# A change to a kernel

A Trainium2 kernel in raw Bass. Each change is traced through the code before it is run; then its result is given, and at the end why.

## The inputs

From the reference program:

~~~python
kernel_name = 'mk_seq_postln_d1_jaxref_r4_79ec0b'
_drawn_inputs = setup_inputs
def setup_inputs(seed: int=0):
    np.random.seed(seed)
    _w = jnp.asarray
    def _L0_attn_setup():
        import jax, jax.numpy as jnp
        import numpy as np
        H = 16
        DK = 128
        DV = 128
        M = 64
        EPS = 1e-05
        CLAMP = 32.0
        ROPE_BASE = 10000.0
        def _rope(x, cos, sin):
            x1, x2 = jnp.split(x, 2, axis=-1)
            return jnp.concatenate([x1 * cos - x2 * sin, x2 * cos + x1 * sin], axis=-1)
        key = jax.random.key(seed)
        ks = jax.random.split(key, 9)
        B, T, D = (1, 512, 512)
        sc = 0.02
        return {'hidden_states': jax.random.normal(ks[0], (B, T, D), jnp.float32), 'Wq': jax.random.normal(ks[1], (H * DK, D), jnp.float32) * sc, 'Wk': jax.random.normal(ks[2], (H * DK, D), jnp.float32) * sc, 'Wv': jax.random.normal(ks[3], (H * DV, D), jnp.float32) * sc, 'Wg': jax.random.normal(ks[4], (H * DV, D), jnp.float32) * sc, 'Wo': jax.random.normal(ks[5], (D, H * DV), jnp.float32) * sc, 'Ws1': jax.random.normal(ks[6], (16, D), jnp.float32) * sc, 'Ws2': jax.random.normal(ks[7], (H * M, 16), jnp.float32) * sc, 'bs2': jnp.zeros((H * M,), jnp.float32), 'g_norm_weight': jnp.ones((DV,), jnp.float32)}
    _L0_attn_in = _L0_attn_setup()
    def _L0_ffn_setup():
        import jax, jax.numpy as jnp
        import numpy as np
        key = jax.random.key(seed)
        k1, k2, k3, k4 = jax.random.split(key, 4)
        B, S, D_IN, D_OUT = (4, 1024, 512, 512)
        x = jax.random.normal(k1, (B, S, D_IN), dtype=jnp.float32)
        weight = jax.random.normal(k2, (D_OUT, D_IN), dtype=jnp.float32) * 0.02
        scale_weight = jax.random.uniform(k3, (D_OUT,), dtype=jnp.float32, minval=0.5, maxval=1.5)
        bias = jax.random.normal(k4, (D_OUT,), dtype=jnp.float32) * 0.02
        return {'x': x, 'weight': weight, 'scale_weight': scale_weight, 'bias': bias}
    _L0_ffn_in = _L0_ffn_setup()
    _d = {'L0_attn_hidden_states': _L0_attn_in['hidden_states'], 'L0_attn_Wq': _L0_attn_in['Wq'], 'L0_attn_Wk': _L0_attn_in['Wk'], 'L0_attn_Wv': _L0_attn_in['Wv'], 'L0_attn_Wg': _L0_attn_in['Wg'], 'L0_attn_Wo': _L0_attn_in['Wo'], 'L0_attn_Ws1': _L0_attn_in['Ws1'], 'L0_attn_Ws2': _L0_attn_in['Ws2'], 'L0_attn_bs2': _L0_attn_in['bs2'], 'L0_attn_g_norm_weight': _L0_attn_in['g_norm_weight'], 'L0_ffn_weight': _L0_ffn_in['weight'], 'L0_ffn_scale_weight': _L0_ffn_in['scale_weight'], 'L0_ffn_bias': _L0_ffn_in['bias']}
    _x0 = _d['L0_attn_hidden_states']
    _d['L0_attn_hidden_states'] = jax.random.normal(jax.random.fold_in(jax.random.key(seed), 1), (4, 512, 512), dtype=_x0.dtype)
    del _x0
    return _d
def setup_inputs(seed=0):
    import zlib
    import numpy as np
    out = dict(_drawn_inputs(seed))
    spreads = {'L0_attn_bs2': (0.0, 0.8), 'L0_attn_g_norm_weight': (1.0, 0.2)}
    factors = {'L0_attn_Wq': 8.0,
     'L0_attn_Wk': 8.0,
     'L0_attn_Ws1': 8.0,
     'L0_attn_Ws2': 8.0,
     'L0_ffn_bias': 3.39}
    for name, (base, spread) in spreads.items():
        noise = np.random.default_rng([zlib.crc32(name.encode()), seed]).standard_normal(out[name].shape)
        drawn = base * np.exp(spread * noise) if base else spread * noise
        out[name] = jnp.asarray(drawn.astype(out[name].dtype))
    for name, factor in factors.items():
        out[name] = (out[name] * factor).astype(out[name].dtype)
    return out
~~~

## The kernel

This version passes the check below. Parts that the changes do not touch are left out, as marked.

~~~python
from contextlib import ExitStack
import concourse.bass as bass
from concourse import mybir
P = 128
BATCH, T, D = 4, 512, 512
HEADS, DK, DV, M = 16, 128, 128, 64
RANK = 16
HG = 4
GROUPS = HEADS // HG
CB = T // P
CHUNKS = BATCH * CB
STEPS = GROUPS * CHUNKS
KT = D // P
F = HG * DK
H = HG * M
CLAMP, EPS = 32.0, 1e-5
SCALE = DK ** -0.5
WQ, WK, WV, WG, WO = range(5)
# ... lines 19 to 30 left out
def gated_slot_attention_block(nc, hs_cols, hs_rows, w_groups, ws1, small_in, ffn_w, ffn_scale, ffn_bias, out):
    with ExitStack() as ctx:
# ... lines 33 to 41 left out
        wo_hi, wo_lo = sb("wo_hi", HG * D, F32R), sb("wo_lo", HG * D, F32R)
        w_raw = [sb(f"w_raw{s}", KT * F) for s in range(2)]
        ws2_part = sb("ws2_part", HEADS * M, F32R)
        wf_hi, wf_lo = w_hi[WQ], w_lo[WQ]
# ... lines 46 to 48 left out
        minus_half = sb("minus_half", HG)
# ... lines 50 to 53 left out
        u_all = sb("u_all", CHUNKS * P, F32R)
        masked, o_sq, kT = [sb(n, F)[:, :] for n in ("masked", "o_sq", "kT")]
        gate = [sb(f"gate{s}", F)[:, :] for s in range(2)]
        kv = [sb(f"kv{s}", 2 * F)[:, :] for s in range(2)]
        prob, okT, s_clip = [sb(n, H)[:, :] for n in ("prob", "okT", "s_clip")]
        es = [sb(f"es{s}", H)[:, :] for s in range(2)]
# ... lines 60 to 62 left out
        qT = [sb(f"qT{s}", HG * 2 * P) for s in range(2)]
        rope_a, rope_b = sb("rope_a", F), sb("rope_b", F)
        esT = sb("esT", H)
        enzT = sb("enzT", H)
        cumsT = [sb(f"cumsT{s}", H) for s in range(2)]
        ok_max, p_sum, sum_sq = sb("ok_max", HG), sb("p_sum", HG), sb("sum_sq", HG)
        eps_sum, var, rms = sb("eps_sum", HG), sb("var", HG), sb("rms", HG)
        pT, states, s1 = sb("pT", H), sb("states", 2 * H), sb("s1", H)
        o_gated = sb("o_gated", F)
        oT = sb("oT", 2 * F, F32R)
        oT_hi, oT_lo = oT[:, 0:F], oT[:, F:2 * F]
        ws2_low = oT
        part = [sb(f"part{s}", D) for s in range(2)]
        bank_qv, bank_kg, bank_t, bank_a, bank_c, bank_e = [
            bank(n) for n in ("bank_qv", "bank_kg", "bank_t", "bank_a", "bank_c", "bank_e")]
        s1_acc = bank_e[:, H:2 * H]
# ... lines 79 to 85 stand in the diff
            start = 512 * (h % 2) + P * (h // 2)
            return bank_wo[:, start:start + P]
        def o_of(h):
            start = 512 * (h % 2) + H + P * (h // 2)
            return bank_wo[:, start:start + P]
        def okT_of(h):
            rows, at = slice(64 * (h % 2), 64 * (h % 2) + 64), H + P * (h // 2)
            return bank_wo[rows, at:at + P]
        def paired(bank_half):
            return bank_wo[:, :].rearrange("p (e k r x) -> p e k r x", e=2, k=2, x=P)[:, :, bank_half, :, :]
        def by_parity(ap):
            return ap.rearrange("p (r e x) -> p e r x", e=2, x=P)
# ... lines 98 to 102 left out
        x1_bias, y_row, z = [[t[:, :] for t in four] for four in (
            (qT[0][:, 0:D], kv[0][:, 0:D], kv[1][:, 0:D], qT[0][:, D:2 * D]), (kT, kv[0][:, D:2 * D], kv[1][:, D:2 * D], o_sq), (gate[0], gate[1], masked, rope_a))]
        banks_T, banks_ffn = (bank_c, bank_e, bank_a, bank_s), (bank_qv, bank_kg, bank_t, bank_o)
# ... lines 106 to 115 left out
        first_hi_made, first_lo_made = sem("first_hi_made"), sem("first_lo_made")
# ... lines 117 to 119 left out
        halves_set, ones_set, ws2_made = sem("halves_set"), sem("ones_set"), sem("ws2_made")
# ... lines 121 to 123 left out
        w_hi_made, w_lo_made, wk_lo_made, wo_hi_made, wo_lo_made = [
            sem(n) for n in ("w_hi_made", "w_lo_made", "wk_lo_made", "wo_hi_made", "wo_lo_made")]
        q_mm, k_mm, v_mm, g_mm, s_mm, out_mm = [sem(n) for n in ("q_mm", "k_mm", "v_mm", "g_mm", "s_mm", "out_mm")]
        a_mm, okT_mm, w2_mm, o_mm, states_mm, esT_mm = [
            sem(n) for n in ("a_mm", "okT_mm", "w2_mm", "o_mm", "states_mm", "esT_mm")]
        kT_mm, pT_mm, ok_mm, oT_mm, s1_mm = [sem(n) for n in ("kT_mm", "pT_mm", "ok_mm", "oT_mm", "s1_mm")]
        s1_made, k_states_made = sem("s1_made"), sem("k_states_made")
        q_turned, q_summed, k_turned, k_summed = [sem(n) for n in ("q_turned", "q_summed", "k_turned", "k_summed")]
        kT_made, v_made, states_made, a_masked, w2_masked = [
            sem(n) for n in ("kT_made", "v_made", "states_made", "a_masked", "w2_masked")]
        th_made, gate_made, s_clipped, es_made, esT_made, cumsT_made = [
            sem(n) for n in ("th_made", "gate_made", "s_clipped", "es_made", "esT_made", "cumsT_made")]
        ok_scaled, ok_maxed, ok_shifted, prob_made, prob_summed, pT_made = [
            sem(n) for n in ("ok_scaled", "ok_maxed", "ok_shifted", "prob_made", "prob_summed", "pT_made")]
        o_squared, sq_summed, eps_scaled, var_made, rms_made, o_gated_made, o_norm_made = [
            sem(n) for n in ("o_squared", "sq_summed", "eps_scaled", "var_made", "rms_made", "o_gated_made",
# ... lines 140 to 149 left out
        biased_made, x1T_mm, x1T_hi_made, x1T_lo_made, ffn_mm, y_made = [
            sem(n) for n in ("biased_made", "x1T_mm", "x1T_hi_made", "x1T_lo_made", "ffn_mm", "y_made")]
# ... lines 152 to 156 left out
        def carried(u, c):
            return u * (CB - 1) + (c + 1)
        def all_steps_in_line(body):
            for u in range(GROUPS * BATCH):
                g, b = divmod(u, BATCH)
                last = b == BATCH - 1
                changes = last and g < GROUPS - 1
# ... lines 164 to 168 left out
        def next_raw_in(m, g):
            return g * 6 + (5 if m == WK else 6) if SLOT[m] == 0 else g * 2 + (1 if m == WQ else 2)
# ... lines 171 to 188 left out
        def has_low_rank(i):
            return i % 2 == 1 and i + 3 <= CHUNKS
# ... lines 191 to 194 left out
        def per_head(ap, n=HG):
            return ap.rearrange("p (h x) -> p h x", h=n)
# ... lines 197 to 200 left out
        def last_phase(eng, lag_max, tick, begin=LAST, before=LAST, after={}):
# ... lines 202 to 212 left out
        def kv_of(slot, which):
            return kv[slot].rearrange("p (h e x) -> p h e x", e=2, x=P)[:, :, which, :]
# ... lines 215 to 218 left out
        def _(sp):
            def load_hs(slot, chunk):
                sp.dma_start(hs_raw[slot][:, :], hs_cols[chunk]).then_inc(hs_in[slot], 16)
            def load_x(slot, row):
                sp.dma_start(part[slot][:, :], row).then_inc(part_in[slot], 16)
            def load_w(m, g):
                sp.dma_start(w_raw[SLOT[m]][:, :], w_groups[g, m]).then_inc(w_in[SLOT[m]], 16)
            def w_split(hi, lo):
                sp.wait_ge(w_hi_made, hi)
                sp.wait_ge(w_lo_made, lo)
            def load_first(m, k):
                sp.dma_start(first_raw[m][k], w_groups[0, m][:, first_cols(k)]).then_inc(first_in[m][k], 16)
            sp.dma_start(hs_first[:, :], hs_cols[0]).then_inc(first_hs_in, 16)
# ... lines 232 to 234 left out
            for k in range(KT):
                load_first(WK, k)
            sp.dma_start(small[:, 0:TABLE_COLS], small_in[:, 0:TABLE_COLS]).then_inc(const_in, 16)
            sp.dma_start(ws1_raw[:, :], ws1).then_inc(ws1_in, 16)
            for k in range(KT):
                load_first(WV, k)
            sp.dma_start(small[:, TABLE_COLS:], small_in[:, TABLE_COLS:]).then_inc(ws2_in, 16)
            for k in range(KT):
                load_first(WG, k)
            load_hs(0, 2)
            sp.wait_ge(q_mm, 2)
            sp.wait_ge(u_mm, 2)
            sp.wait_ge(hs_lo_made, 2)
            load_hs(1, 3)
            sp.wait_ge(k_mm, 1)
            sp.wait_ge(first_lo_made, KT * WK + KT)
            load_w(WO, 0)
            sp.wait_ge(g_mm, 1)
            def load_row(j, s):
                sp.dma_start(x_row[s], x_dram[j + (1 + STEPS)]).then_inc(x_in[s], 16)
            def row_free(j):
                sp.wait_ge(norm_sems[FIRST][ROWS], j + (1 - LAST))
            def step(u, g, b, c, last, left):
                if left == CB - 1:
                    sp.dma_start(w_raw[1][:, :], ffn_w).then_inc(w_in[1], 16)
                    sp.dma_start(scale_row[:, :], ffn_scale.partition_broadcast(P)).then_inc(scale_in, 16)
                if left == 1:
                    sp.wait_ge(wf_hi_made, 1)
                    sp.wait_ge(wf_lo_made, 1)
                    for j in range(LAST):
                        load_row(j, j)
                if not left:
                    sp.wait_ge(k_summed, STEPS)
                    sp.dma_start(bias_row[:, :], ffn_bias.partition_broadcast(P)).then_inc(bias_in, 16)
                i = done(u, c)
                if i + 4 <= STEPS:
                    sp.wait_ge(hs_hi_made, i + 2)
                    sp.wait_ge(hs_lo_made, i + 2)
# ... lines 273 to 281 stand in the diff
                    if last:
                        load_w(WK, g + 1)
                    else:
                        load_w(WO, g)
                if c == 2 and last:
                    w_split(g * 4 + 1, g * 3 + 1)
                    load_w(WV, g + 1)
                stores = parts_of((c + 1) % 2, u * (CB // 2) + (c + 1) // 2)
                if stores > 0:
                    sp.wait_ge(stored[(c + 1) % 2], stores * 16)
                row = u * CB + c
                load_x((c + 1) % 2, hs_rows[row] if row < CHUNKS else x_dram[row + 1])
# ... lines 294 to 299 stand in the diff
            all_steps_in_line(step)
            for j in range(LAST, 2 * LAST):
                row_free(j)
                load_row(j, j % LAST)
            sp.wait_ge(part_made, STEPS)
            sp.dma_start(x_dram[STEPS + CHUNKS], part[0][:, :]).then_inc(stored[0], 16)
            for s in range(2):
                sp.wait_ge(stored[s], 16 * LOOP_STORES[s])
            with sp.Fori(2, CHUNKS // LAST) as r:
# ... lines 309 to 311 left out
            for s in range(LAST):
                sp.wait_ge(z_out[s], 16 * CHUNKS // LAST)
        @block.gpsimd
        def _(pool):
            pool.memset(minus_half[:, :], -0.5).then_inc(halves_set, 1)
            pool.memset(ones[:, :], 1.0).then_inc(ones_set, 1)
            def hs_split(j, counted=1):
                pool.wait_ge(hs_hi_made, j)
                pool.tensor_tensor(in_pair(hs_lo, j), tiles_of(hs_raw[(j - 1) % 2][:, :]),
                                   in_pair(hs_hi, j).bitcast(F32), ALU.subtract).then_inc(hs_lo_made, counted)
            def q_sum(n):
                pair, half = half_of(n)
                pool.wait_ge(q_turned, n)
                pool.tensor_tensor(qT[pair % 2][:, F * half:F * half + F], rope_a[:, :], rope_b[:, :], ALU.add
                                   ).then_inc(q_summed, 1)
            def k_sum(slot, n):
                pool.wait_ge(k_turned, n)
                pool.tensor_tensor(kv_of(slot, 0), per_head(rope_a[:, :]), per_head(rope_b[:, :]), ALU.add).then_inc(k_summed, 1)
            hs_split(2, 2)
# ... lines 331 to 333 left out
            hs_split(3)
            hs_split(4)
            def tick(t, s):
                j, slot, there = staged(t, s, 2)
                if there:
                    pool.wait_ge(norm_sems[FIRST][ROWS], j + 1)
                    pool.tensor_tensor(x1_bias[slot], x1[slot], bias_row[:, :], ALU.add).then_inc(biased_made, 1)
                for which, lag in ((FIRST, 0), (SECOND, 4)):
                    j, slot, there = staged(t, s, lag)
                    if there:
                        var_eps, rstd = norms[which][VAR_EPS][slot], norms[which][RSTD][slot]
                        pool.wait_ge(norm_sems[which][VAR_EPS], j + 1)
                        pool.tensor_tensor(rstd[:, :], var_eps[:, :], minus_half[:, 0:1], ALU.pow
                                           ).then_inc(norm_sems[which][RSTD], 1)
# ... lines 348 to 354 left out
            def step(u, g, b, c, last, left):
# ... lines 356 to 362 left out
                if left:
# ... lines 364 to 366 left out
                    if last and c == 2:
                        pool.wait_ge(w_hi_made, g * 4 + 2)
                        pool.tensor_tensor(w_lo[WK][:, :], w_raw[SLOT[WK]][:, :], w_hi[WK][:, :].bitcast(F32),
                                           ALU.subtract).then_inc(wk_lo_made, 1)
# ... lines 371 to 381 left out
        def _(act):
            def copy(dst, src, scale=1.0):
                return act.activation(dst, src, ACT.Copy, scale=scale)
            def u_hi(n, chunks=1):
                act.wait_ge(u_mm, n)
                if n > chunks:
                    act.wait_ge(u_made, n - chunks)
                cols = slice(0, P * chunks)
                act.activation(u_rounded[:, cols], u_acc[:, cols], ACT.Identity, bias=one_row
                               ).then_inc(u_hi_made, chunks)
                copy(u_scaled[:, cols], u_acc[:, cols], u_of_own).then_inc(u_hi_made, chunks)
            def ws2_hi(a, b):
                copy(ws2_low[:, a:b], ws2_raw[:, a:b]).then_inc(ws2_made, 1)
                copy(ws2_raw[:, a:b], ws2_raw[:, a:b], w_of_own).then_inc(ws2_made, 1)
# ... lines 396 to 399 left out
            def w_split(m, loads):
                act.wait_ge(w_in[SLOT[m]], 16 * loads)
                copy(w_hi[m][:, :], w_raw[SLOT[m]][:, :]).then_inc(w_hi_made, 1)
            def hs_split(j, counted=1):
                act.wait_ge(hs_in[(j - 1) % 2], hs_loaded(j))
                copy(in_pair(hs_hi, j), tiles_of(hs_raw[(j - 1) % 2][:, :])).then_inc(hs_hi_made, counted)
            def exp_s(slot, n):
                act.wait_ge(s_clipped, n)
                act.activation(es[slot][:, :], s_clip[:, :], ACT.Exp).then_inc(es_made, 1)
            def from_bank(dst, src, wait, n, made):
                act.wait_ge(wait, n)
                copy(dst, src).then_inc(made, 1)
            for k in (1, 3):
                act.dma_start(first_raw[WQ][k], w_groups[0, WQ][:, first_cols(k)]).then_inc(first_in[WQ][k], 16)
# ... lines 414 to 429 left out
            from_bank(kv_of(0, 1), per_head(bank_qv[:, :]), v_mm, 1, v_made)
            hs_split(4)
            act.wait_ge(g_mm, 1)
            act.activation(gate[0][:, :], bank_kg[:, :], ACT.Tanh, scale=0.5).then_inc(th_made, 1)
            from_bank(esT[:, :], esT_acc, esT_mm, 1, esT_made)
            from_bank(kT[:, :], bank_t[:, :], kT_mm, 1, kT_made)
            ws2_hi(H, GROUPS * H)
            def rows(which, j, slot, src, dst):
                neg_mean, rstd, shift = [norms[which][k][slot] for k in (NEG_MEAN, RSTD, SHIFT)]
                act.wait_ge(norm_sems[which][RSTD], j + 1)
                act.activation(shift[:, :], neg_mean[:, :], ACT.Copy, scale=rstd[:, 0:1]
                               ).then_inc(norm_sems[which][SHIFT], 1)
                act.wait_ge(norm_sems[which][SHIFT], j + 1)
                act.activation(dst, src, ACT.Identity, bias=shift[:, 0:1], scale=rstd[:, 0:1]
# ... lines 444 to 447 left out
            def tick(t, s, turn=True):
                j, slot, there = staged(t, s, 1)
                if there and turn:
                    turned_x1(j, slot)
                j, slot, there = staged(t, s, 0)
                if there:
                    rows(FIRST, j, slot, x_row[slot], x1[slot])
                j, slot, there = staged(t, s, 4)
                if there:
                    if not isinstance(j, int) or j >= LAST:
                        act.wait_ge(z_out[slot], (j - slot) * (16 // LAST))
                    rows(SECOND, j, slot, y_row[slot], z[slot])
                    act.wait_ge(norm_sems[SECOND][ROWS], j + 1)
                    act.dma_start(out[j], z[slot]).then_inc(z_out[slot], 16)
            def step(u, g, b, c, last, left):
                i, n = done(u, c), done(u, c, 1)
                if last and c == 3:
                    act.wait_ge(w_in[SLOT[WV]], 16 * next_raw_in(WV, g))
                    for half, made in enumerate((wv_half_made, w_hi_made)):
                        cols = slice(KT * F // 2 * half, KT * F // 2 * (half + 1))
                        copy(w_hi[WV][:, cols], w_raw[SLOT[WV]][:, cols]).then_inc(made, 1)
                if c % 2 and i + 4 <= STEPS:
# ... lines 470 to 486 stand in the diff
                    copy(wf_hi[:, :], w_raw[1][:, :]).then_inc(wf_hi_made, 1)
                act.wait_ge(ok_shifted, i)
# ... lines 489 to 499 stand in the diff
                    act.wait_ge(w_in[0], wo_in(g, b) * 16)
# ... lines 501 to 521 stand in the diff
            from_bank(oT_hi, bank_o[:, :], oT_mm, STEPS, oT_hi_made)
            tick(4, 0, turn=False)
            last_phase(act, 4, tick, begin=5, before=2 * LAST)
        @block.vector
        def _(dve):
            def minus_hi(dst, src, hi):
                return dve.tensor_tensor(dst, src, hi.bitcast(F32), ALU.subtract)
            def u_lo(n, chunks=1):
                dve.wait_ge(u_hi_made, 2 * n)
                cols = slice(0, P * chunks)
                dve.scalar_tensor_tensor(u_all[:, P * (n - chunks):P * n], u_rounded[:, cols].bitcast(F32), u_of_hi,
                                         u_scaled[:, cols], ALU.mult, ALU.add).then_inc(u_made, chunks)
            def ws2_lo(a, b, n):
                dve.wait_ge(ws2_made, n)
                dve.scalar_tensor_tensor(ws2_part[:, a:b], ws2_low[:, a:b].bitcast(F32), w_of_hi,
                                         ws2_raw[:, a:b], ALU.mult, ALU.add).then_inc(ws2_made, 1)
            def first_lo(m, begin=0, end=KT):
                for k in range(begin, end):
                    dve.wait_ge(first_hi_made, KT * m + k + 1)
                    minus_hi(w_lo[m][:, first_cols(k)], first_raw[m][k], w_hi[m][:, first_cols(k)]
                             ).then_inc(first_lo_made, 1)
            def rotate(chunk, bank_in, turned, n):
                halves = "p (r x) -> p r x"
                x = bank_in[:, :].rearrange(halves, x=DK // 2)
                dve.tensor_tensor(rope_a[:, :].rearrange(halves, x=DK // 2), x,
                                  over_heads(cos_t[:, 64 * chunk:64 * chunk + 64], 2 * HG), ALU.mult)
                sins = sin_t[:, 128 * chunk:128 * chunk + 128]
                for half in range(2):
                    x = bank_in[:, :].rearrange("p (h e x) -> p h e x", e=2, x=DK // 2)[:, :, 1 - half, :]
                    y = rope_b[:, :].rearrange("p (h e x) -> p h e x", e=2, x=DK // 2)[:, :, half, :]
                    last = dve.tensor_tensor(y, x, over_heads(sins[:, 64 * half:64 * half + 64]), ALU.mult)
                last.then_inc(turned, 1)
            def rotate_q(n, bank_in):
                pair, _ = half_of(n)
                at = slice(2 * P * (pair % 2), 2 * P * (pair % 2) + 2 * P)
                dve.wait_ge(q_mm, n)
# ... lines 558 to 560 left out
                for to, off in ((slice(0, 64), slice(64, P)), (slice(64, P), slice(0, 64))):
                    last = dve.tensor_tensor(rope_b[to, :].rearrange(two_heads, h=2),
                                             bank_in[off, :].rearrange(two_heads, h=2),
                                             sin_q[to, at].unsqueeze(1).broadcast_to([64, 2, 2 * P]), ALU.mult)
                last.then_inc(q_turned, 1)
            def rotate_k(chunk, n):
                dve.wait_ge(k_mm, n)
                if n + 1 <= STEPS:
                    dve.wait_ge(q_summed, n + 1)
                else:
                    dve.wait_ge(k_summed, n - 1)
                rotate(chunk, bank_kg, k_turned, n)
            def w_split(m, n):
                dve.wait_ge(w_hi_made, n)
                minus_hi(w_lo[m][:, :], w_raw[SLOT[m]][:, :], w_hi[m][:, :]).then_inc(w_lo_made, 1)
            def wv_split_half(g, half):
                m = WV
                if half:
                    dve.wait_ge(w_hi_made, g * 4 + 3)
                else:
                    dve.wait_ge(wv_half_made, g + 1)
                cols = slice(KT * F // 2 * half, KT * F // 2 * (half + 1))
                part_made = minus_hi(w_lo[m][:, cols], w_raw[SLOT[m]][:, cols], w_hi[m][:, cols])
                if half:
                    part_made.then_inc(w_lo_made, 1)
# ... lines 586 to 588 left out
            def clip(n):
                dve.wait_ge(s_mm, n)
                dve.tensor_scalar(s_clip[:, :], slots_acc, CLAMP, -CLAMP, ALU.min, ALU.max).then_inc(s_clipped, 1)
            def make_gate(slot, n):
                dve.wait_ge(th_made, n)
                dve.scalar_tensor_tensor(gate[slot][:, :], gate[slot][:, :], 1.0, bank_kg[:, :], ALU.add, ALU.mult
                                         ).then_inc(gate_made, 1)
            def make_enz(slot, n, first):
                dve.wait_ge(esT_made, n)
# ... lines 598 to 657 left out
            def tick(t, s, split=True):
                first, second, middle = [staged(t, s, lag) for lag in (0, 4, 2)]
                if first[2]:
                    j, slot, _ = first
                    dve.wait_ge(x_in[slot], (j - slot) * (16 // LAST) + 16)
                    stats(FIRST, slot, x_row[slot])
                if second[2]:
                    j, slot, _ = second
                    dve.wait_ge(ffn_mm, j + 1)
                    dve.wait_ge(biased_made, j + 1)
                    dve.tensor_tensor(y_row[slot], banks_ffn[slot][:, :], x1_bias[slot], ALU.add).then_inc(y_made, 1)
                    dve.wait_ge(y_made, j + 1)
                    stats(SECOND, slot, y_row[slot])
                if first[2]:
                    dve.wait_ge(norm_sems[FIRST][STATS], first[0] + 1)
                if second[2]:
                    dve.wait_ge(norm_sems[SECOND][STATS], second[0] + 1)
                if middle[2] and split:
                    j, slot, _ = middle
                    x1T_split(j, slot)
                for which, (j, slot, there) in ((FIRST, first), (SECOND, second)):
                    if there:
                        mean_var(which, slot)
                for which, (j, slot, there) in ((FIRST, first), (SECOND, second)):
                    if there:
                        norm_factors(which, j, slot)
            def step(u, g, b, c, last, left):
                i, n = done(u, c), done(u, c, 1)
                if last and c == 3:
                    wv_split_half(g, 0)
# ... lines 688 to 693 stand in the diff
                dve.scalar_tensor_tensor(okT, okT_acc, SCALE, enzT[:, :], ALU.mult, ALU.mult).then_inc(ok_scaled, 1)
                if i > 1:
# ... lines 696 to 705 stand in the diff
                dve.tensor_tensor(per_head(prob), per_head(ok_acc), over_columns(ok_max[:, :], M), ALU.subtract
# ... lines 707 to 715 stand in the diff
                dve.tensor_tensor(pT[:, :], bank_t[:, 0:H], enzT[:, :], ALU.mult).then_inc(pT_made, 1)
# ... lines 717 to 728 stand in the diff
                    split_ffn()
                if left == 1:
                    tick(0, 0)
                    tick(1, 1)
                if not left:
                    tick(3, 3)
                if i > 1:
                    dve.wait_ge(out_mm, i - 1)
                    dve.wait_ge(part_in[c % 2], parts_of(c % 2, u * (CB // 2) + c // 2 + 1) * 16)
                    dve.tensor_tensor(part[c % 2][:, :], bank_a[:, :], part[c % 2][:, :], ALU.add
                                      ).then_inc(part_made, 1)
                mask_w2(i)
                if not left:
# ... lines 742 to 748 stand in the diff
                dve.tensor_tensor(by_parity(o_gated[:, :]), paired(1), by_parity(gate[c % 2]), ALU.mult
                                  ).then_inc(o_gated_made, 1)
                dve.tensor_reduce(sum_sq[:, :], per_head(o_sq[:, :]), AX.X, ALU.add).then_inc(sq_summed, 1)
                dve.wait_ge(sq_summed, i)
                dve.wait_ge(eps_scaled, i)
                dve.scalar_tensor_tensor(var[:, :], sum_sq[:, :], 4.0 / DV, eps_sum[:, :], ALU.mult, ALU.add
                                         ).then_inc(var_made, 1)
                if left:
                    mask_a(n)
                if i == 1:
                    ws2_lo(H, GROUPS * H, 5)
# ... lines 760 to 764 left out
            def last_oT():
                lo(oT_lo, bank_o[:, :], oT_hi, oT_hi_made, STEPS, oT_lo_made)
            def last_part():
                dve.wait_ge(out_mm, STEPS)
                dve.wait_ge(part_in[0], STEPS // 2 * 16)
                dve.tensor_tensor(part[0][:, :], bank_a[:, :], part[0][:, :], ALU.add).then_inc(part_made, 1)
            tick(4, 0, split=False)
            last_oT()
            tick(5, 1)
            last_part()
            last_phase(dve, 4, tick, begin=6, before=2 * LAST)
        @block.tensor
        def _(pe):
# ... lines 778 to 786 left out
            def project_q(n, dst, k):
                pair, half = half_of(n)
                hi, lo = cols((hs_hi[pair % 2], hs_lo[pair % 2]), 2 * P * k, 2 * P)
                for x in range(2):
                    w_cols = slice(F * k + P * (2 * half + x), F * k + P * (2 * half + x) + P)
                    out_cols = dst[:, 2 * P * x:2 * P * x + 2 * P]
                    pe.matmul(out_cols, w_hi[WQ][:, w_cols], hi, start=k == 0 and x == 0, stop=False,
                              skip_group_check=True)
                    pe.matmul(out_cols, w_hi[WQ][:, w_cols], lo, start=False, stop=False, skip_group_check=True)
                    mm = pe.matmul(out_cols, w_lo[WQ][:, w_cols], hi, start=False, stop=k == KT - 1,
                                   skip_group_check=True)
                return mm
            def project(m, dst, j):
                for k in range(KT):
                    mm = product(dst[:, :], chunk_tile(j, k),
                                 cols((w_hi[m], w_lo[m]), F * k, F), start=k == 0, stop=k == KT - 1)
                return mm
# ... lines 804 to 807 left out
            def w_ready(hi, lo):
                pe.wait_ge(w_hi_made, hi)
                pe.wait_ge(w_lo_made, lo)
# ... lines 811 to 828 left out
            def low_rank_pair(n):
                pair, _ = half_of(n)
                for k in range(KT):
                    hi, lo = cols((hs_hi[pair % 2], hs_lo[pair % 2]), 2 * P * k, 2 * P)
                    pe.matmul(u_acc, ws1_split[:, P * k:P * k + P], hi, start=k == 0, stop=False,
                              skip_group_check=True)
# ... lines 835 to 849 left out
            for k in range(KT):
                pe.wait_ge(first_in[WQ][k], 16)
                for e, hs in enumerate((hs_first, hs_raw[1])):
                    if k == 0 and e == 1:
                        pe.wait_ge(hs_in[1], hs_loaded(2))
                    for n, dst in ((1, bank_qv), (2, bank_a)):
# ... lines 856 to 860 left out
                        if k == KT - 1 and e == 1:
                            mm.then_inc(q_mm, 1)
            first_project(WK, bank_kg).then_inc(k_mm, 1)
# ... lines 864 to 866 left out
            pe.wait_ge(q_turned, 1)
            first_project(WV, bank_qv).then_inc(v_mm, 1)
            pe.wait_ge(u_hi_made, 2)
            low_rank(hs_raw[1])
            pe.wait_ge(ws2_made, 3)
            pe.wait_ge(u_made, 1)
            pe.matmul(slots_acc, u_all[:, 0:P], ws2_part[:, 0:H], start=True, stop=True).then_inc(s_mm, 1)
            pe.wait_ge(k_turned, 1)
            first_project(WG, bank_kg).then_inc(g_mm, 1)
            turn_es(0, 1)
            pe.wait_ge(k_summed, 1)
            transposes(kv[0], apart=2 * P).then_inc(kT_mm, 1)
            pe.wait_ge(q_turned, 2)
# ... lines 880 to 892 left out
            def tick(t, s):
                j, slot, there = staged(t, s, 2)
                if there:
                    ffn(j, slot)
                j, slot, there = staged(t, s, 0)
                if there:
                    turn_x1(j, slot)
            def step(u, g, b, c, last, left):
                i, n = done(u, c), done(u, c, 1)
                now, nxt = c % 2, (c + 1) % 2
                w_set = (g * 4 + 8) if last and c == CB - 1 else g * 4 + 4
                if i + 2 <= STEPS:
# ... lines 905 to 907 left out
                    pe.wait_ge(v_made, i)
                    if last and c == 2:
                        w_ready(g * 4 + 1, g * 3 + 1)
                    if i == 1:
                        pe.wait_ge(first_lo_made, KT * WQ + KT)
                    for k in range(KT):
                        mm = project_q(i + 2, bank_qv, k)
                    mm.then_inc(q_mm, 1)
                if has_low_rank(i):
                    pe.wait_ge(ws1_lo_made, 1)
# ... lines 918 to 923 stand in the diff
                pe.wait_ge(a_masked, i)
                if c:
                    pe.wait_ge(states_made, carried(u, c - 1))
                    pe.wait_ge(s1_made, carried(u, c - 1))
                for h in range(HG):
                    head = slice(P * h, P * h + P)
                    mm = pe.matmul(okT_of(h), es[now][:, M * h:M * h + M], masked[:, head], start=h < 2,
                                   stop=c == 0, skip_group_check=True)
                if c:
                    for h in range(HG):
                        mm = pe.matmul(okT_of(h), s1[:, M * h:M * h + M], qT_of(i, h), start=False, stop=True,
                                       skip_group_check=True)
                mm.then_inc(okT_mm, 1)
                if i > 1:
                    pe.wait_ge(o_norm_made, i - 1)
                    transposes(o_gated).then_inc(oT_mm, 1)
# ... lines 940 to 952 stand in the diff
                for r in range(2):
                    mm = pe.transpose(ok_acc[:, P * r:P * r + P], okT[:, P * r:P * r + P], ident)
                mm.then_inc(ok_mm, 1)
                if not left:
# ... lines 957 to 976 stand in the diff
                transposes(prob, HG // 2).then_inc(pT_mm, 1)
                if c == 1:
                    pe.wait_ge(wo_hi_made, u + 1)
                    pe.wait_ge(wo_lo_made, u + 1)
                if i > 1:
                    for h in range(HG):
                        mm = product(bank_a[:, :], cols((oT_hi, oT_lo), P * h, P), cols((wo_hi, wo_lo), D * h, D),
                                     start=h == 0, stop=h == HG - 1)
# ... lines 985 to 992 stand in the diff
                if c:
                    for h in range(HG):
                        rows, at = slice(64 * (h % 2), 64 * (h % 2) + 64), slice(P * (h // 2), P * (h // 2) + P)
                        mm = pe.matmul(o_of(h), pT[rows, at], s2_of(h), start=False, stop=False,
# ... lines 997 to 1027 stand in the diff
                    scores(n)
                if c < CB - 1:
                    pe.wait_ge(k_states_made, carried(u, c))
                    pe.wait_ge(esT_made, n)
                    for r in range(2):
                        mm = pe.transpose(s1_acc[:, P * r:P * r + P], states[:, 2 * P * r:2 * P * r + P], ident)
                    mm.then_inc(s1_mm, 1)
            def ws2_cols(g, next_group):
                g = g + 1 if next_group else g
                return ws2_part[:, bass.ds(g * H, H)]
            all_steps_in_line(step)
            ffn(1, 1)
            pe.wait_ge(o_gated_made, STEPS)
            turn_x1(3, 3)
            ffn(2, 2, 0, KT // 2)
            pe.wait_ge(o_norm_made, STEPS)
            for h in range(HG):
# ... lines 1045 to 1047 left out
            def last_out():
                pe.wait_ge(oT_lo_made, STEPS)
                for h in range(HG):
                    mm = product(bank_a[:, :], cols((oT_hi, oT_lo), P * h, P), cols((wo_hi, wo_lo), D * h, D),
                                 start=h == 0, stop=h == HG - 1)
# ... lines 1053 to 1055 left out
            last_phase(pe, 2, tick, begin=5, before=2 * LAST, after={5: lambda: pe.wait_ge(part_made, STEPS)})
def kernel(**inputs):
# ... lines 1058 to 1062 left out
    hs = arr("L0_attn_hidden_states").reshape(CHUNKS, P, D)
    hs_cols = hs.reshape(CHUNKS, P, KT, P).transpose(0, 3, 2, 1).reshape(CHUNKS, P, KT * P)
# ... lines 1065 to 1119 left out
~~~

## The check

Each version is built for the chip and then run in the instruction-level simulator with its race detector on. The run must end, and the outputs must be finite and agree with the reference within bounds. A version can fail by a data race, a semaphore race, a deadlock, NaN or inf, wrong values, a read of memory that it has not written, or a refusal by the build. The simulator fills memory that was never written with NaN and refuses most reads of bytes that still belong to an earlier tile.

## Change 1, to the kernel above

~~~diff
--- before.py
+++ after.py
@@ -79,7 +79,8 @@
         esT_acc = bank_e[:, 0:H]
         bank_wo = ctx.enter_context(nc.psum_tensor("bank_wo", [P, 1024], F32))
         bank_s, bank_o = bank_wo[:, 0:512], bank_wo[:, 512:1024]
-        slots_acc = okT_acc = bank_wo[:, H:2 * H]
+        okT_acc = bank_wo[:, H:2 * H]
+        slots_acc = bank_e[:, 0:H]
         ok_acc = bank_wo[:, 512:512 + H]
         u_acc = bank_wo[:, 512:512 + 2 * P]
         def w2_of(h):
@@ -273,9 +274,6 @@
                     load_hs(c % 2, (i + 3) % CHUNKS)
                 if c == 0 and last:
                     load_w(WQ, g + 1)
-                if c == 3 and last:
-                    sp.wait_ge(wk_lo_made, g + 1)
-                    load_w(WG, g + 1)
                 if c == 1 and left >= CB:
                     sp.wait_ge(wo_hi_made, u + 1)
                     sp.wait_ge(wo_lo_made, u + 1)
@@ -294,6 +292,9 @@
                 if row:
                     sp.wait_ge(part_made, row)
                     sp.dma_start(x_dram[row + CHUNKS], part[c % 2][:, :]).then_inc(stored[c % 2], 16)
+                if c == 2 and last:
+                    sp.wait_ge(wk_lo_made, g + 1)
+                    load_w(WG, g + 1)
                 if c == 3 and last:
                     w_split(g * 4 + 4, g * 3 + 3)
                     load_w(WO, g + 1)
@@ -470,17 +471,24 @@
                     hs_split(i + 3)
                 if not left:
                     tick(1, 1)
+                if last and c == 3:
+                    w_split(WG, next_raw_in(WG, g))
                 if has_low_rank(i):
                     u_hi(i + 3, 2)
+                if last and c == 1:
+                    act.wait_ge(q_mm, i + 2)
+                    w_split(WQ, next_raw_in(WQ, g))
+                if left:
+                    exp_s((c + 1) % 2, n)
+                    from_bank(kv_of((c + 1) % 2, 1), per_head(bank_qv[:, :]), v_mm, n, v_made)
+                if not left:
+                    tick(1, 1)
                 if i > 1:
                     if i == 2:
                         act.wait_ge(ws2_made, 6)
                     from_bank(oT_hi, bank_t[:, :], oT_mm, i - 1, oT_hi_made)
-                if last and c == 1:
-                    act.wait_ge(q_mm, i + 2)
-                    w_split(WQ, next_raw_in(WQ, g))
-                if last and c == 3:
-                    w_split(WG, next_raw_in(WG, g))
+                if last and c == 2:
+                    w_split(WK, next_raw_in(WK, g))
                 if left == CB - 2:
                     act.wait_ge(wf_scaled_made, KT)
                     act.wait_ge(q_mm, STEPS)
@@ -489,11 +497,11 @@
                 act.activation(prob, prob, ACT.Exp).then_inc(prob_made, 1)
                 if not left:
                     tick(2, 2)
+                if c % 2 and i + 4 <= STEPS:
+                    hs_split(i + 4)
                 if left:
-                    exp_s((c + 1) % 2, n)
-                    from_bank(kv_of((c + 1) % 2, 1), per_head(bank_qv[:, :]), v_mm, n, v_made)
-                if last and c == 2:
-                    w_split(WK, next_raw_in(WK, g))
+                    act.wait_ge(g_mm, n)
+                    act.activation(gate[(c + 1) % 2][:, :], bank_kg[:, :], ACT.Tanh, scale=0.5).then_inc(th_made, 1)
                 if c == 0:
                     if i > 1:
                         act.wait_ge(out_mm, i - 1)
@@ -501,21 +509,18 @@
                     copy(wo_hi[:, :], w_raw[0][:, :], gn).then_inc(wo_hi_made, 1)
                 if left == 1:
                     tick(0, 0)
-                if c % 2 and i + 4 <= STEPS:
-                    hs_split(i + 4)
                 if left:
                     from_bank(esT[:, :], esT_acc, esT_mm, n, esT_made)
-                    act.wait_ge(g_mm, n)
-                    act.activation(gate[(c + 1) % 2][:, :], bank_kg[:, :], ACT.Tanh, scale=0.5).then_inc(th_made, 1)
                     from_bank(kT[:, :], bank_t[:, :], kT_mm, n, kT_made)
                 if not left:
                     tick(3, 3)
-                act.wait_ge(o_mm, i)
-                act.activation(by_parity(o_sq[:, :]), paired(1), ACT.Square).then_inc(o_squared, 1)
                 if c < CB - 1:
                     act.wait_ge(states_mm, carried(u, c))
                     copy(state_of(states, 0), state_of(bank_c, 0)).then_inc(k_states_made, 1)
                     copy(state_of(states, 1), state_of(bank_c, 1)).then_inc(states_made, 1)
+                act.wait_ge(o_mm, i)
+                act.activation(by_parity(o_sq[:, :]), paired(1), ACT.Square).then_inc(o_squared, 1)
+                if c < CB - 1:
                     from_bank(s1[:, :], s1_acc, s1_mm, carried(u, c), s1_made)
             all_steps_in_line(step)
             turned_x1(3, 3)
@@ -688,6 +693,15 @@
                 if i + 2 <= STEPS:
                     dve.wait_ge(k_summed, i)
                     rotate_q(i + 2, bank_qv)
+                if last and c == 3:
+                    wv_split_half(g, 1)
+                if left:
+                    clip(n)
+                    rotate_k((c + 1) % CB, n)
+                if i == 1:
+                    first_lo(WG)
+                if last and c == 3:
+                    w_split(WG, g * 4 + 4)
                 if not left:
                     x1T_split(0, 0)
                 dve.wait_ge(okT_mm, i)
@@ -696,10 +710,6 @@
                     lo(oT_lo, bank_t[:, :], oT_hi, oT_hi_made, i - 1, oT_lo_made)
                 if has_low_rank(i):
                     u_lo(i + 3, 2)
-                if i == 1:
-                    first_lo(WG, 0, 2)
-                if last and c == 3:
-                    wv_split_half(g, 1)
                 dve.wait_ge(ok_mm, i)
                 dve.tensor_reduce(ok_max[:, :], per_head(ok_acc), AX.X, ALU.max).then_inc(ok_maxed, 1)
                 dve.wait_ge(ok_maxed, i)
@@ -707,9 +717,6 @@
                                   ).then_inc(ok_shifted, 1)
                 if not left:
                     tick(2, 2, split=False)
-                if left:
-                    rotate_k((c + 1) % CB, n)
-                    clip(n)
                 dve.wait_ge(prob_made, i)
                 dve.tensor_reduce(p_sum[:, :], per_head(prob), AX.X, ALU.add).then_inc(prob_summed, 1)
                 dve.wait_ge(pT_mm, i)
@@ -717,12 +724,10 @@
                 dve.wait_ge(prob_summed, i)
                 dve.scalar_tensor_tensor(eps_sum[:, :], p_sum[:, :], 4 * EPS, p_sum[:, :], ALU.mult, ALU.mult
                                          ).then_inc(eps_scaled, 1)
-                if i == 1:
-                    first_lo(WG, 2, 4)
                 if last and c == 1:
                     w_split(WQ, g * 4 + 1)
-                if last and c == 3:
-                    w_split(WG, g * 4 + 4)
+                if left:
+                    make_gate((c + 1) % 2, n)
                 if left == CB - 1:
                     scale_ffn()
                 if left == CB - 2:
@@ -742,7 +747,6 @@
                     x1T_split(2, 2)
                 if left:
                     make_enz((c + 1) % 2, n, c == CB - 1)
-                    make_gate((c + 1) % 2, n)
                 dve.wait_ge(o_squared, i)
                 if i > 1:
                     dve.wait_ge(oT_mm, i - 1)
@@ -918,6 +922,31 @@
                     if i > 1:
                         pe.wait_ge(o_gated_made, i - 1)
                     low_rank_pair(i + 2)
+                changes = last and c == CB - 1
+                if left:
+                    pe.wait_ge(gate_made, i)
+                    if changes:
+                        pe.wait_ge(wk_lo_made, g + 1)
+                    if i == 1:
+                        pe.wait_ge(first_lo_made, KT * WK + KT)
+                    project(WK, bank_kg, n).then_inc(k_mm, 1)
+                    pe.wait_ge(esT_made, i)
+                    if c:
+                        pe.wait_ge(s1_made, carried(u, c - 1))
+                    if changes:
+                        pe.wait_ge(ws2_made, 6)
+                    u_cols = slice(P * (i % CHUNKS), P * (i % CHUNKS) + P)
+                    pe.matmul(slots_acc, u_all[:, u_cols], ws2_cols(g, changes), start=True, stop=True
+                              ).then_inc(s_mm, 1)
+                    if i + 2 <= STEPS:
+                        pe.wait_ge(q_turned, i + 2)
+                    else:
+                        pe.wait_ge(v_made, i)
+                    if changes:
+                        w_ready(g * 4 + 3, g * 3 + 2)
+                    if i == 1:
+                        pe.wait_ge(first_lo_made, KT * WV + KT)
+                    project(WV, bank_qv, n).then_inc(v_mm, 1)
                 if not left:
                     pe.wait_ge(states_made, carried(u, c - 1))
                     turn_x1(0, 0)
@@ -940,13 +969,6 @@
                 if not left:
                     pe.wait_ge(esT_made, i)
                     turn_x1(1, 1)
-                if left:
-                    pe.wait_ge(gate_made, i)
-                    if last and c == CB - 1:
-                        pe.wait_ge(wk_lo_made, g + 1)
-                    if i == 1:
-                        pe.wait_ge(first_lo_made, KT * WK + KT)
-                    project(WK, bank_kg, n).then_inc(k_mm, 1)
                 pe.wait_ge(ok_scaled, i)
                 if has_low_rank(i):
                     pe.wait_ge(u_hi_made, 2 * (i + 3))
@@ -957,20 +979,12 @@
                     pe.wait_ge(wf_lo_made, 1)
                     ffn(0, 0)
                 if left:
-                    if last and c == CB - 1:
-                        pe.wait_ge(ws2_made, 6)
-                    u_cols = slice(P * (i % CHUNKS), P * (i % CHUNKS) + P)
-                    pe.matmul(slots_acc, u_all[:, u_cols], ws2_cols(g, last and c == CB - 1), start=True,
-                              stop=True).then_inc(s_mm, 1)
-                    if i + 2 <= STEPS:
-                        pe.wait_ge(q_turned, i + 2)
-                    else:
-                        pe.wait_ge(v_made, i)
-                    if last and c == CB - 1:
-                        w_ready(g * 4 + 3, g * 3 + 2)
+                    pe.wait_ge(k_turned, n)
+                    if changes:
+                        w_ready(g * 4 + 4, g * 3 + 3)
                     if i == 1:
-                        pe.wait_ge(first_lo_made, KT * WV + KT)
-                    project(WV, bank_qv, n).then_inc(v_mm, 1)
+                        pe.wait_ge(first_lo_made, KT * WG + KT)
+                    project(WG, bank_kg, n).then_inc(g_mm, 1)
                 pe.wait_ge(prob_made, i)
                 if i > 1:
                     pe.wait_ge(oT_lo_made, i - 1)
@@ -985,8 +999,6 @@
                     mm.then_inc(out_mm, 1)
                 pe.wait_ge(pT_made, i)
                 pe.wait_ge(esT_made, i)
-                if left:
-                    pe.wait_ge(s_clipped, n)
                 for h in range(HG):
                     rows, at = slice(64 * (h % 2), 64 * (h % 2) + 64), slice(P * (h // 2), P * (h // 2) + P)
                     mm = pe.matmul(w2_of(h), esT[rows, at], pT[rows, at], start=True, stop=True)
@@ -997,31 +1009,24 @@
                                        skip_group_check=True)
                 mm.then_inc(w2_mm, 1)
                 if left:
-                    pe.wait_ge(esT_made, i)
                     turn_es(nxt, n)
-                    pe.wait_ge(k_turned, n)
-                    if last and c == CB - 1:
-                        w_ready(g * 4 + 4, g * 3 + 3)
-                    if i == 1:
-                        pe.wait_ge(first_lo_made, KT * WG + KT)
-                    project(WG, bank_kg, n).then_inc(g_mm, 1)
                     pe.wait_ge(k_summed, n)
                     transposes(kv[nxt], apart=2 * P).then_inc(kT_mm, 1)
                 if not left:
                     pe.wait_ge(part_made, i - 1)
                     turn_x1(2, 2)
+                if c < CB - 1:
+                    for h in range(HG):
+                        mm = pe.matmul(bank_c[64 * (h % 2):64 * (h % 2) + 64, 2 * P * (h // 2):2 * P * (h // 2) + 2 * P],
+                                       es[now][:, M * h:M * h + M], kv[now][:, 2 * P * h:2 * P * h + 2 * P],
+                                       start=c == 0 and h < 2, stop=True, skip_group_check=True)
+                    mm.then_inc(states_mm, 1)
                 pe.wait_ge(w2_masked, i)
                 for h in range(HG):
                     head = slice(P * h, P * h + P)
                     mm = pe.matmul(o_of(h), masked[:, head], kv[now][:, 2 * P * h + P:2 * P * h + 2 * P], start=False, stop=True,
                                    skip_group_check=True)
                 mm.then_inc(o_mm, 1)
-                if c < CB - 1:
-                    for h in range(HG):
-                        mm = pe.matmul(bank_c[64 * (h % 2):64 * (h % 2) + 64, 2 * P * (h // 2):2 * P * (h // 2) + 2 * P],
-                                       es[now][:, M * h:M * h + M], kv[now][:, 2 * P * h:2 * P * h + 2 * P],
-                                       start=c == 0 and h < 2, stop=True, skip_group_check=True)
-                    mm.then_inc(states_mm, 1)
                 if left:
                     if i > 1:
                         pe.wait_ge(part_made, i - 1)
~~~

### Trace

1. The diff, in order.
   - `slots_acc` moves from `bank_wo[:, H:2 * H]` to `bank_e[:, 0:H]`, the columns of `esT_acc`.
   - SP: `load_w(WG, g + 1)` moves from `c == 3` to late in `c == 2`.
   - ACT, first hunk: splits of WG, WQ and WK are reordered, `exp_s` and the V copy move early, and `if not left: tick(1, 1)` is added.
   - ACT, other hunks: hs_split and Tanh move up, the states copies go before `o_sq`.
   - DVE: `wv_split_half(g, 1)`, `clip`, `rotate_k`, `first_lo(WG)` and the WG split move before okT; `make_gate` moves before `make_enz`.
   - PE: K, slots and V products move before okT, G before the prob wait, the states products before `o_mm`. The `s_clipped` wait goes.

2. Bank sharing of `slots_acc`. PE writes `bank_e[:, 0:H]` after `pe.wait_ge(esT_made, i)` and, for c > 0, `s1_made`. These say ACT has read `esT_acc` and `s1_acc`. DVE reads in `clip(n)`, then ACT `exp_s` waits `s_clipped`. `turn_es(nxt, n)` depends on the new es (its own wait lines are left out), so on the clip. `start=True` clears the bank's bits, but both neighbours have already been read. The dropped `s_clipped` wait guarded w2 against the old place in `bank_wo`; slots are no longer there. Closed.

3. Weights at a group change. WK and WG share w_raw[0] by `next_raw_in` (g*6+5 and g*6+6). SP at c == 2 waits `wk_lo_made >= g + 1` before loading WG; Pool makes that at c == 2 after `w_hi_made >= g*4+2`, which ACT gives in its WK split at c == 2.
   - Can ACT overwrite w_hi[WK] while the K product still reads it? ACT waits `v_mm >= n` in the same step first, and V follows K on PE, whose matmuls complete in program order. Closed.
   - WG at c == 3: ACT waited `g_mm` for this chunk during the Tanh of c == 2. Its load needs `part_made >= row`, given by DVE in step c == 2. Closed, no cycle.

4. Does the new order deadlock at a middle trip, i = 10, n = 11? PE: Q(12) after `v_made 10`, K(11) after `gate_made 10` (made in the previous step), slots, then V after `q_turned 12`. DVE: rotate_q(12) needs `k_summed 10` and `q_mm 12`; clip needs `s_mm 11`; rotate_k needs `k_mm 11` and `q_summed 12`. ACT `exp_s` needs `s_clipped 11`, and the V copy needs `v_mm 11`. Every producer stands before its consumer. With c == 3 and a change, DVE's half WV split waits `w_hi_made g*4+3`, which ACT issues at the step's start, and PE's V waits `w_lo_made g*3+2` from it. No cycle.

5. First trip, i = 1. PE K waits `first_lo_made` 8, V waits 12, G waits 16. DVE gives the WG parts in `first_lo(WG)` after `clip(2)` and `rotate_k(.., 2)`, which need only K and slots. Where the WV parts are made is left out. G is reached after `ok_scaled 1`, later on DVE. Closed on the printed lines.

6. Gate: the Tanh for n is after `g_mm n`, and that product waits `k_turned n`, which DVE raises after it has done the previous step's gate read. The kv V half for n is rewritten after ACT's earlier wait on the previous step's `o_mm`. The states copies wait `states_mm` and precede `s1_mm`. Closed.

7. The ACT hunk at the final step, left == 0, i = 64. The context already has
   `if not left: tick(1, 1)` after `hs_split(i + 3)`, with no minus sign. The hunk adds a second `if not left: tick(1, 1)` below the V copy. Between them, `has_low_rank(64)` is false (64 is even) and `if left` is false. Does ACT run the tick twice? Nothing printed removes the first, so yes.

8. What the second tick does. By the left == 1 call `tick(0, 0)`, row j = 0 is done: SHIFT = 1 and ROWS = 1. First `tick(1, 1)`: lag 1 calls `turned_x1(0, 0)`, and lag 0 calls `rows(FIRST, 1, 1, x_row[1], x1[1])`. That waits RSTD >= 2, writes shift[1] (SHIFT = 2), waits SHIFT >= 2, writes x1[1] (ROWS = 2).
   The second call repeats all of it. RSTD >= 2 holds already. shift[1] is written again, while `act.wait_ge(norm_sems[which][SHIFT], j + 1)` asks for 2, reached before this write. So the Identity reads shift[1] with its own second writer unordered. The Trainium skill on ScalarE queues says strict FIFO, but its VectorE page measured that a ScalarE accumulator output used as the next op's `scale` operand is read stale without a semaphore; queue order does not close this.

9. Does some other engine touch the same bytes? ROWS = 2 after the first call frees Pool's `tick`-style read for x1_bias of slot 1 and PE's `turn_x1(1, 1)`, which reads x1[1]. ACT's second write of x1[1] waits for neither reader. Likewise `turned_x1(0, 0)` (body left out) turns out the high part of x1T for slot 0 once more, while DVE's `x1T_split(0, 0)` and PE's `ffn(0, 0)` use that part after the first count. No wait on ACT between the two calls orders these.

10. The counts run on. After the second call SHIFT = 3 and ROWS = 3. `tick(2, 2)` for j = 2 raises SHIFT to 4 but waits for 3, already met: shift[2] is read without its write being awaited. A `turn_x1(2, 2)` that needs ROWS of 3 can go before x1[2] is written. Values may also come out wrong or NaN, but only after the unordered pairs of steps 8 and 9. Could it hang instead? The extra counts only satisfy `wait_ge` sooner, so no wait is starved by them.

11. Ranking. The main loop's reordering closes. The repeated `tick(1, 1)` exists on every schedule; it first yields unordered accesses to shift[1], x1[1] and the x1T high part in the last step, and then surplus counts. A race detector would be expected to report the data race before any value is compared; a semaphore race report is the lesser alternative, since all the surplus increments come from ACT in order. Forecast: data race.

Verdict before the run: it fails with a data race (chance of passing: 4 in 100).

### Result

The version failed with a data race.

~~~text
PsumBankConflict: PSUM bank conflict (core 0): Activation READ(bank_c) and the earlier DVE READ(bank_c) both use PSUM bank 4, partitions 0-31, and nothing orders them: the earlier instruction is DVE instruction #1592 and engine Activation is only synchronized with DVE instructions through #1584.
Prior Instruction I-6308 : DVE TensorTensor wait:S[x1T_hi_made]>=1 out=[dt.float32r@w_lo2_set:[[2048, 128], [1, 512]]] in=[dt.float32@bank_c_set:[[512, 128], [1, 512]], dt.float32@w_hi2_set:[[2048, 128], [1, 512]]] op=AluOpType.subtract  update:S[x1T_lo_made]++1
Current Instruction I-2996 : ACT Activation wait:S[x1T_mm]>=1 out=[dt.float32r@w_hi2_set:[[2048, 128], [1, 512]]] in=[dt.float32@bank_c_set:[[512, 128], [1, 512]], 0, 1, 0] func=ActivationFunctionType.Copy  update:S[x1T_hi_made]++1
~~~

## Trying a fix

Steps 7 and 9 found it. I-2996 is the added tick's second `turned_x1(0, 0)`: it reads `bank_c` behind `x1T_mm` >= 1, already met, while DVE's I-6308, instruction #1592, reads bank 4. Activation is ordered only through #1584. Each row needs one tick.

~~~diff
--- before.py
+++ after.py
@@ -482,6 +482,4 @@
                     exp_s((c + 1) % 2, n)
                     from_bank(kv_of((c + 1) % 2, 1), per_head(bank_qv[:, :]), v_mm, n, v_made)
-                if not left:
-                    tick(1, 1)
                 if i > 1:
                     if i == 2:
~~~

One `tick(1, 1)` remains in ACT's last step, as in the passing kernel, so the second read of `bank_c` and the surplus counts of `x1T_hi_made`, SHIFT and ROWS disappear. The moved products, clips and splits stay, and the main loop's waits close on the printed lines. The risk is a fault later in the last step or in `last_phase`, hidden by this stop, since some buffer aliases of the tail are left out. A pass is the likelier end. Chance of passing: 88 in 100.

The patched version passed the check.

The pass confirms that the repeated call caused the stop. The body of `turned_x1` is left out; the wait and operands in the message identify the instruction as the one for row 0. "Each row needs one tick" is loose: a row passes through several ticks at different lags and needs each stage once, and the second `tick(1, 1)` repeated one stage of row 0 and one of row 1. The patched version was not run on a chip. The patch cures the fault by removing the second set of reads, writes and counts; it adds no wait and gives up no overlap. Every other hunk of the change stays, though no run tested one alone. The feared later fault did not appear, and the printed lines show no other repeated block.

## Why change 1 failed

Two engines' accesses to one PSUM bank and quadrant need an order even when both only read: the message shows it, and the Trainium skill's PSUM page counts reads against reads. In the passing kernel ACT reads `bank_c` for row 0 once, and DVE's read waits for the count of `x1T_hi_made` that this read raises, so the pair is ordered. The repeated call reads the bank again after that count has released DVE.

A chip could be harmed too, not run: the skill measured such read pairs raising `PSUM_COLLISION` and mostly returning wrong data when they overlap. ACT's rewrite of the high part also races DVE's read.

The trace in hindsight. The forecast was right. Step 7 decided it, and step 9 named the x1T high part that the message shows, without naming the `bank_c` read conflict. Step 8 misapplies a page: "its VectorE page measured that a ScalarE accumulator output used as the next op's `scale` operand is read stale" concerns an accumulator output, while shift[1] is an ordinary activation output used as bias; the stale-read claim is carried over, not measured. Step 5's "which need only K and slots" is incomplete: `rotate_k(.., 2)` also waits for `q_summed` of 3, as step 4 counts for its own trip. Step 11's list, "shift[1], x1[1] and the x1T high part", is incomplete: it omits `bank_c`, on which the reported pair stands. Steps 2, 5, 8 and 9 leaned on left-out bodies. The surplus SHIFT and ROWS counts of step 10 were shown by no run, and the patched version, with one call, does not make them.

To carry over. When a diff moves or adds a block that raises semaphores, check in the context lines that no other copy stands: a block repeated with the same counts finds its waits already met and can touch the same bank and buffers beside the readers that its first count released.
